# A change to a kernel

A Trainium2 kernel in Tile for eight cores. Each change is traced through the code before it is run; then its result is given, and at the end why.

## The inputs

From the reference program:

~~~python
kernel_name = 'mk_sandwich_d1_jaxref_r4_ffcc90'
~~~

The reference program's inputs, by name, type and shape, before any split over the cores:

~~~text
L0_attn_x: bfloat16 [4, 512, 512]
L0_attn_wq: bfloat16 [2048, 512]
L0_attn_wk: bfloat16 [512, 512]
L0_attn_wv: bfloat16 [512, 512]
L0_attn_wo: bfloat16 [512, 2048]
L0_attn_q_norm_w: bfloat16 [2048]
L0_attn_k_norm_w: bfloat16 [512]
L0_ffn_gate_w: bfloat16 [1408, 512]
L0_ffn_up_w: bfloat16 [1408, 512]
L0_ffn_down_w: bfloat16 [512, 1408]
L0_ffn_gate_s: bfloat16 [1408]
L0_ffn_up_s: bfloat16 [1408]
L0_ffn_down_s: bfloat16 [512]
~~~

## The kernel

This version passes the check below.

~~~python
import numpy as np
import concourse.bass as bass
import concourse.tile as tile
from concourse import mybir
from concourse.masks import make_identity
BF = mybir.dt.bfloat16
F32 = mybir.dt.float32
ALU = mybir.AluOpType
ACT = mybir.ActivationFunctionType
GROUPS = [list(range(8))]
JS = ("core_a", "core_b")
ALL = ("core_a", "core_b", "hbm")
NH = 32
ND = 4
NV = NH - ND
def decay_tables():
    s = np.arange(128)[:, None, None]
    off = np.array([0, 128, 256])[None, :, None]
    slope = (2.0 ** (-0.25 * np.arange(ND, NH)))[None, None, :]
    return np.exp(slope * (s - off - 64.0)).astype(np.float32)
def input_shard_spec():
    return {
        "L0_attn_x": (JS, None, None),
        "L0_attn_wq": (JS, "hbm"),
        "L0_attn_wk": (JS, "hbm"),
        "L0_attn_wv": (JS, "hbm"),
        "L0_attn_wo": ("hbm", JS),
        "L0_ffn_gate_w": (ALL, None),
        "L0_ffn_up_w": (ALL, None),
        "L0_ffn_gate_s": (ALL,),
        "L0_ffn_up_s": (ALL,),
        "L0_ffn_down_w": (ALL, None),
        "L0_ffn_down_s": (ALL,),
    }
def kernel(tc, ins, outs):
    nc = tc.nc
    out = outs[0]
    X = ins["L0_attn_x"]
    par = nc.sync.partition_id() % 2
    with (
        tc.sbuf_pool(name="const", bufs=1) as cp,
        tc.sbuf_pool(name="work", bufs=4) as wp,
        tc.psum_pool(name="ps", bufs=4) as pp,
    ):
        def bank(dtype=F32, cols=512, tag="s"):
            return pp.tile([128, cols], dtype, name="ps" + tag, tag=tag, bufs=4 if tag == "s" else 2)
        ident = cp.tile([128, 128], BF, name="ident")
        make_identity(nc, ident[:])
        ones = cp.tile([128, 128], BF, name="ones")
        nc.vector.memset(ones[:], 1.0)
        mhalf = cp.tile([128, 4], F32, name="mhalf")
        nc.vector.memset(mhalf[:], -0.5)
        half = cp.tile([128, 1], BF, name="half")
        nc.vector.memset(half[:], 0.5)
        wk_n = cp.tile([128, 256], BF, name="wk_n")
        nc.scalar.dma_start(out=wk_n[:], in_=ins["L0_attn_wk"][:, :])
        xs = cp.tile([128, 4, 512], BF, name="xs")
        nc.sync.dma_start(
            out=xs[:, 0:3, :],
            in_=X[0, bass.ds((1 - par) * 128, 384), :].rearrange("(t p) d -> p t d", p=128),
        )
        wq_n = cp.tile([128, 4, 256], BF, name="wq_n")
        wq_v = ins["L0_attn_wq"].rearrange("(h r d) m -> h d r m", h=2, r=4)
        for h in range(2):
            nc.scalar.dma_start(out=wq_n[64 * h:64 * h + 64], in_=wq_v[h])
        nc.sync.dma_start(out=xs[:, 3, :], in_=X[0, bass.ds(par * 128, 128), :])
        wv_n = cp.tile([128, 256], BF, name="wv_n")
        nc.scalar.dma_start(out=wv_n[:], in_=ins["L0_attn_wv"][:, :])
        table = nc.inline_tensor(
            np.stack([np.zeros((128, 1)), np.ones((128, 1))]).astype(np.float32), name="parity"
        )
        flag = cp.tile([128, 1], F32, name="flag")
        nc.sync.dma_start(
            out=flag[:], in_=table[bass.ds(par, 1), :, :].rearrange("a p o -> (a p) o")
        )
        ftab = nc.inline_tensor(decay_tables(), name="decays")
        fac = cp.tile([128, 3, NV], F32, name="fac")
        nc.sync.dma_start(out=fac[:], in_=ftab[:, :, :])
        wo_n = cp.tile([128, 2, 512], BF, name="wo_n")
        nc.scalar.dma_start(
            out=wo_n[:], in_=ins["L0_attn_wo"].rearrange("(t p) c -> p t c", p=128)
        )
        gun, sbc = [], []
        for nm in ("gate", "up"):
            w = ins[f"L0_ffn_{nm}_w"]
            t = cp.tile([128, 2, 512], BF, name=f"{nm}n")
            nc.sync.dma_start(out=t[:, 0], in_=w[0:128, :])
            nc.sync.dma_start(out=t[0:48, 1], in_=w[128:176, :])
            c = cp.tile([128, 176], BF, name=f"{nm}c")
            nc.sync.dma_start(out=c[:], in_=ins[f"L0_ffn_{nm}_s"].rearrange("(o p) -> o p", o=1).to_broadcast([128, 176]))
            gun.append(t)
            sbc.append(c)
        dn = cp.tile([64, 1408], BF, name="dn")
        nc.sync.dma_start(out=dn[:], in_=ins["L0_ffn_down_w"][:, :])
        dc = cp.tile([128, 64], BF, name="dc")
        nc.sync.dma_start(out=dc[:], in_=ins["L0_ffn_down_s"].rearrange("(o p) -> o p", o=1).to_broadcast([128, 64]))
        qn = cp.tile([32, 2, 64], BF, name="qn")
        kn = cp.tile([8, 2, 64], BF, name="kn")
        for i in range(2):
            nc.scalar.dma_start(
                out=qn[:, i, :], in_=ins["L0_attn_q_norm_w"].rearrange("(h d) -> h d", d=64)
            )
            nc.scalar.dma_start(
                out=kn[:, i, :], in_=ins["L0_attn_k_norm_w"].rearrange("(h d) -> h d", d=64)
            )
        sk = cp.tile([128, 256], BF, name="sk")
        sq = cp.tile([128, 1024], BF, name="sq")
        sv = cp.tile([128, 256], BF, name="sv")
        so = cp.tile([128, 1024], BF, name="so")
        sgu = cp.tile([128, 8, 176], BF, name="sgu")
        sd = cp.tile([128, 704], BF, name="sd")
        gk = cp.tile([128, 8, 256], BF, name="gk", tag="gk")
        gq = cp.tile([128, 8, 1024], BF, name="gq", tag="gq")
        gv = cp.tile([128, 8, 256], BF, name="gv", tag="gv")
        go = cp.tile([128, 8, 1024], BF, name="go")
        ggu = cp.tile([128, 8, 8, 176], BF, name="ggu")
        gd = cp.tile([128, 8, 704], BF, name="gd")
        pt = bank(BF, 1024)
        for k in range(2):
            nc.tensor.transpose(pt[:, 128 * k:128 * k + 128], wk_n[:, 128 * k:128 * k + 128], ident[:])
        nc.vector.tensor_copy(sk[:], pt[:, 0:256])
        pt = bank(BF, 1024)
        for k in range(2):
            for r in range(4):
                o = (4 * k + r) * 128
                nc.tensor.transpose(pt[:, o:o + 128], wq_n[:, r, 128 * k:128 * k + 128], ident[:])
        nc.vector.tensor_copy(sq[:, 0:512], pt[:, 0:512])
        nc.scalar.copy(sq[:, 512:1024], pt[:, 512:1024])
        pt = bank(BF, 1024)
        for k in range(2):
            nc.tensor.transpose(pt[:, 128 * k:128 * k + 128], wv_n[:, 128 * k:128 * k + 128], ident[:])
        nc.scalar.copy(sv[:], pt[:, 0:256])
        pt = bank(BF, 1024)
        for r in range(4):
            for t in range(2):
                o = (2 * r + t) * 128
                nc.tensor.transpose(pt[:, o:o + 128], wo_n[:, t, 128 * r:128 * r + 128], ident[:])
        nc.scalar.copy(so[:], pt[:])
        for i in range(2):
            pt = bank(BF, 1024)
            for lo, n in ((0, 128), (128, 48)):
                for k in range(4):
                    nc.tensor.transpose(
                        pt[:, k * 176 + lo:k * 176 + lo + n],
                        gun[i][0:n, lo // 128, 128 * k:128 * k + 128], ident[0:n, 0:n])
            pv = pt[:, 0:704].rearrange("p (k f) -> p k f", k=4)
            sb = sbc[i][:].unsqueeze(1).to_broadcast([128, 4, 176])
            if i == 0:
                nc.vector.tensor_tensor(sgu[:, 0:4, :], pv, sb, op=ALU.mult)
            else:
                nc.vector.scalar_tensor_tensor(sgu[:, 4:8, :], pv, 0.5, sb, op0=ALU.mult, op1=ALU.mult)
        pt = bank(BF, 1024)
        for m in range(11):
            nc.tensor.transpose(
                pt[:, 64 * m:64 * m + 64], dn[:, 128 * m:128 * m + 128], ident[0:64, 0:64]
            )
        nc.vector.tensor_tensor(
            sd[:].rearrange("p (m f) -> p m f", m=11), pt[:, 0:704].rearrange("p (m f) -> p m f", m=11),
            dc[:].unsqueeze(1).to_broadcast([128, 11, 64]), op=ALU.mult)
        pieces = [(gk, sk), (gq, sq), (gv, sv), (go, so), (ggu, sgu), (gd, sd)]
        with tc.collective(
            replica_groups=GROUPS, shared_outs=[g[:] for g, _ in pieces], sems=len(pieces)
        ) as cc:
            for (g, s), sem in zip(pieces, cc.sems):
                if g is ggu:
                    cc.remote_dma_broadcast_einops(g[:], s[:], remote_sem=sem, repeat="R p k f -> S p k R f")
                else:
                    cc.remote_dma_broadcast_einops(g[:], s[:], remote_sem=sem, repeat="R p f -> S p R f")
            for (g, s), sem in zip(pieces, cc.sems):
                cc.wait_inc(sem, 16, acquire=[g[:]])
        dist = cp.tile([128, 3, 128], F32, name="dist")
        nc.gpsimd.iota(dist[:], [[128, 3], [1, 128]], base=0, channel_multiplier=-1,
                       allow_small_or_imprecise_dtypes=True)
        nc.gpsimd.affine_select(out=dist[:], in_=dist[:], pattern=[[128, 3], [1, 128]], base=0,
                                channel_multiplier=-1, compare_op=ALU.is_ge, fill=1.0e6)
        nc.gpsimd.affine_select(out=dist[:], in_=dist[:], pattern=[[-128, 3], [-1, 128]], base=256,
                                channel_multiplier=1, compare_op=ALU.is_ge, fill=1.0e6)
        dec = cp.tile([128, 4, ND, 128], BF, name="dec")
        for h in range(ND):
            nc.scalar.activation(dec[:, 0:3, h, :], dist[:], ACT.Exp, scale=-(2.0 ** (-0.25 * h)))
        frep = cp.tile([128, 4, NV, 65], BF, name="frep", tag="frep")
        for u in range(3):
            nc.scalar.copy(frep[:, u], fac[:, u, :].unsqueeze(2).to_broadcast([128, NV, 65]))
        nc.vector.tensor_scalar(dec[:, 3], dec[:, 1], flag[:], None, op0=ALU.mult)
        nc.vector.tensor_scalar(frep[:, 3], frep[:, 1], flag[:], None, op0=ALU.mult)
        wcol = cp.tile([128, 4, 4], F32, name="wcol")
        pt = bank(BF, 1024)
        nc.tensor.transpose(pt[:, 0:32], qn[:].rearrange("h i d -> h (i d)"), ident[0:32, 0:32])
        nc.tensor.transpose(pt[:, 32:40], kn[:].rearrange("h i d -> h (i d)"), ident[0:8, 0:8])
        knt = cp.tile([128, 8], F32, name="knt")
        nc.vector.tensor_scalar(knt[:], pt[:, 32:40], 0.125, None, op0=ALU.mult)
        for h in range(2):
            sl = slice(64 * h, 64 * h + 64)
            qv = pt[sl, 0:32].rearrange("p (j h r) -> p j h r", j=4, h=2)[:, :, h, :]
            kv = knt[sl].rearrange("p (j h) -> p j h", h=2)[:, :, h:h + 1].to_broadcast([64, 4, 4])
            nc.vector.tensor_tensor(wcol[sl], qv, kv, op=ALU.mult)
        def stats(src, n, nm, eps):
            st = cp.tile([128, n, 6], F32, name=f"st{nm}")
            mv = cp.tile([128, n, 2], F32, name=f"mv{nm}")
            rs = cp.tile([128, n], F32, name=f"rs{nm}")
            for i in range(n):
                nc.vector.bn_stats(st[:, i, :], src[i])
                nc.vector.bn_aggr(mv[:, i, :], st[:, i, :])
            nc.vector.tensor_scalar(rs[:], mv[:, :, 1], eps, None, op0=ALU.add)
            nc.gpsimd.tensor_tensor(rs[:], rs[:], mhalf[:, 0:n], op=ALU.pow)
            return mv, rs
        st1 = cp.tile([128, 4, 6], F32, name="st1")
        mv1 = cp.tile([128, 4, 2], F32, name="mv1")
        nm1 = cp.tile([128, 4], F32, name="nm1")
        hT = cp.tile([128, 4, 512], BF, name="hT")
        for i in range(4):
            nc.vector.bn_stats(st1[:, i, :], xs[:, i, :])
            nc.vector.bn_aggr(mv1[:, i, :], st1[:, i, :])
            hn = wp.tile([128, 512], BF, name="hn", bufs=3)
            if i < 3:
                nc.vector.tensor_scalar(nm1[:, i:i + 1], mv1[:, i, 0:1], -1.0, None, op0=ALU.mult)
                nc.scalar.activation(hn[:], xs[:, i, :], ACT.Identity, bias=nm1[:, i:i + 1])
            else:
                nc.vector.tensor_scalar(hn[:], xs[:, i, :], mv1[:, i, 0:1], None, op0=ALU.subtract)
            pt = bank(BF, 1024)
            for k in range(4):
                nc.tensor.transpose(pt[:, 128 * k:128 * k + 128], hn[:, 128 * k:128 * k + 128], ident[:])
            nc.vector.tensor_copy(
                hT[:, :, 128 * i:128 * i + 128], pt[:, 0:512].rearrange("p (k t) -> p k t", k=4)
            )
        rs1 = cp.tile([128, 4], F32, name="rs1")
        ev1 = cp.tile([128, 4], F32, name="ev1")
        nc.vector.tensor_scalar(rs1[:], mv1[:, :, 1], 1e-5, None, op0=ALU.add)
        nc.vector.tensor_scalar(ev1[:], rs1[:], 1e-6, None, op0=ALU.mult)
        nc.gpsimd.tensor_tensor(rs1[:], rs1[:], mhalf[:], op=ALU.pow)
        blk = cp.tile([128, 2], BF, name="blk")
        nc.vector.memset(blk[:], 0.0)
        for h in range(2):
            nc.vector.memset(blk[64 * h:64 * h + 64, h:h + 1], 1.0)
        kT = cp.tile([128, 4, 512], BF, name="kT")
        ksq = cp.tile([128, 4, 512], BF, name="ksq", tag="C")
        for j in range(4):
            ps = bank()
            for kt in range(4):
                nc.tensor.matmul(
                    ps[:], lhsT=gk[:, 2 * j + kt // 2, 128 * (kt % 2):128 * (kt % 2) + 128],
                    rhs=hT[:, kt, :], start=kt == 0, stop=kt == 3)
            nc.scalar.activation(ksq[:, j, :], ps[:], ACT.Square)
            nc.vector.tensor_copy(kT[:, j, :], ps[:])
        hk = bank(tag="O")
        for t in range(4):
            for j in range(4):
                c = (t * 4 + j) * 2
                nc.tensor.matmul(hk[:, c:c + 2], lhsT=ksq[:, j, 128 * t:128 * t + 128],
                                 rhs=blk[:], start=True, stop=True)
        rk = cp.tile([128, 4], F32, name="rk")
        nc.vector.reduce_sum(rk[:], hk[:, 0:32].rearrange("p (t c) -> p t c", t=4),
                             axis=mybir.AxisListType.X)
        nc.vector.scalar_tensor_tensor(rk[:], rk[:], 1.0 / 512, ev1[:], op0=ALU.mult, op1=ALU.add)
        nc.gpsimd.tensor_tensor(rk[:], rk[:], mhalf[:], op=ALU.pow)
        qT = [[None] * 4 for _ in range(2)]
        def make_q(qt):
            qsq = cp.tile([128, 4, 512], BF, name=f"qsq{qt}", tag="A")
            qw = cp.tile([128, 4, 512], BF, name=f"qw{qt}", tag="B")
            hs = bank(tag="O")
            for j in range(4):
                ps = bank(tag="f")
                for r in range(4):
                    for kt in range(4):
                        o = ((kt % 2) * 4 + r) * 128
                        nc.tensor.matmul(
                            ps[:, 128 * r:128 * r + 128], lhsT=gq[:, 2 * j + kt // 2, o:o + 128],
                            rhs=hT[:, kt, 256 + 128 * qt:384 + 128 * qt], start=kt == 0, stop=kt == 3)
                nc.scalar.activation(qsq[:, j, :], ps[:], ACT.Square)
                nc.vector.tensor_tensor(
                    qw[:, j, :].rearrange("p (r t) -> p r t", r=4), ps[:].rearrange("p (r t) -> p r t", r=4),
                    wcol[:, j, :].unsqueeze(2).to_broadcast([128, 4, 128]), op=ALU.mult)
                for r in range(4):
                    c = (4 * j + r) * 2
                    nc.tensor.matmul(hs[:, c:c + 2], lhsT=qsq[:, j, 128 * r:128 * r + 128],
                                     rhs=blk[:], start=True, stop=True)
            rq = cp.tile([128, 1], F32, name=f"rq{qt}")
            nc.vector.reduce_sum(rq[:], hs[:, 0:32], axis=mybir.AxisListType.X)
            nc.vector.scalar_tensor_tensor(rq[:], rq[:], 1.0 / 2048, ev1[:, 2 + qt:3 + qt],
                                           op0=ALU.mult, op1=ALU.add)
            nc.gpsimd.tensor_tensor(rq[:], rq[:], mhalf[:, 0:1], op=ALU.pow)
            dg = cp.tile([128, 128], BF, name=f"dg{qt}")
            nc.vector.tensor_scalar(dg[:], ident[:], rq[:], None, op0=ALU.mult)
            sp = bank(tag="O")
            nc.tensor.matmul(sp[:, 0:128], lhsT=ones[:], rhs=dg[:], start=True, stop=True)
            rqb = cp.tile([128, 128], BF, name=f"rqb{qt}")
            nc.vector.tensor_copy(rqb[:], sp[:, 0:128])
            for j in range(4):
                t = cp.tile([128, 512], BF, name=f"qT{qt}{j}")
                nc.vector.tensor_tensor(
                    t[:].rearrange("p (r t) -> p r t", r=4),
                    qw[:, j, :].rearrange("p (r t) -> p r t", r=4),
                    rqb[:].unsqueeze(1).to_broadcast([128, 4, 128]), op=ALU.mult)
                qT[qt][j] = t
        V = [cp.tile([128, 8, 65], BF, name=f"V{i}") for i in range(4)]
        for i in range(4):
            nc.gpsimd.memset(V[i][:, :, 64:65], 1.0)
        gv_v = gv[:].rearrange("p (j x) f -> p j x f", x=2)
        def make_v(i):
            ps = bank(tag="f")
            for kt in range(4):
                nc.tensor.matmul(
                    ps[:], lhsT=hT[:, kt, 128 * i:128 * i + 128],
                    rhs=gv_v[:, :, kt // 2, 128 * (kt % 2):128 * (kt % 2) + 128],
                    start=kt == 0, stop=kt == 3)
            nc.scalar.activation(V[i][:, :, 0:64], ps[:].rearrange("p (g d) -> p g d", g=8),
                                 ACT.Copy, scale=rs1[:, i:i + 1])
        def scale_v(slot, u):
            t = cp.tile([128, NV, 65], BF, name=f"vd{slot}{u}")
            n = NV // 4
            nc.vector.tensor_tensor(
                t[:].rearrange("p (g r) d -> p g r d", r=4),
                V[slot][:, ND // 4:8, :].unsqueeze(2).to_broadcast([128, n, 4, 65]),
                frep[:, u].rearrange("p (g r) d -> p g r d", r=4), op=ALU.mult)
            return t
        UNITS = (((0, 2), (1, 1), (2, 0)), ((3, 0), (0, 3)))
        aT_all = cp.tile([128, 2, 16, 128], BF, name="aT")
        a_t = [cp.tile([128, 2048], BF, name=f"a{qt}", tag=("gk", "gv")[qt]) for qt in range(2)]
        aT = [aT_all[:, qt] for qt in range(2)]
        def attention(qt):
            vd = [scale_v(slot, u) for slot, u in UNITS[qt]]
            for j in range(4):
                probs = [[], []]
                for n, (slot, u) in enumerate(UNITS[qt]):
                    es = []
                    for h in range(2):
                        sl = slice(64 * h, 64 * h + 64)
                        ps = bank()
                        nc.tensor.matmul(
                            ps[:], lhsT=kT[sl, j, 128 * slot:128 * slot + 128],
                            rhs=qT[qt][j][sl, :], start=True, stop=True)
                        es.append(ps)
                    for h in range(2):
                        g = 2 * j + h
                        p = wp.tile([128, 512], BF, name="p", bufs=12)
                        nc.scalar.activation(p[:], es[h][:], ACT.Exp, scale=rk[:, slot:slot + 1])
                        if 4 * g < ND:
                            nc.vector.tensor_tensor(
                                p[:], p[:], dec[:, u, 4 * g:4 * g + 4, :].rearrange("p r t -> p (r t)"),
                                op=ALU.mult)
                        elif u in (0, 2):
                            sgn = 1 if u == 0 else -1
                            pv = p[:].rearrange("p (r t) -> p r t", r=4)
                            nc.gpsimd.affine_select(
                                out=pv, in_=pv, pattern=[[0, 4], [sgn, 128]], base=0,
                                channel_multiplier=-sgn, compare_op=ALU.is_ge, fill=0.0)
                        probs[h].append(p)
                for h in range(2):
                    g = 2 * j + h
                    O = bank(tag="O")
                    for r in range(4):
                        for n, (slot, u) in enumerate(UNITS[qt]):
                            head = 4 * g + r
                            rhs = V[slot][:, g, :] if head < ND else vd[n][:, head - ND, :]
                            nc.tensor.matmul(
                                O[:, 65 * r:65 * r + 65], lhsT=probs[h][n][:, 128 * r:128 * r + 128],
                                rhs=rhs, start=n == 0, stop=n == len(UNITS[qt]) - 1)
                    Ov = O[:, 0:260].rearrange("p (r c) -> p r c", c=65)
                    rc = wp.tile([128, 4, 1], F32, name="rc", bufs=3)
                    nc.vector.reciprocal(rc[:], Ov[:, :, 64:65])
                    nc.vector.tensor_tensor(
                        a_t[qt][:, 256 * g:256 * g + 256].rearrange("p (r d) -> p r d", r=4),
                        Ov[:, :, 0:64], rc[:].to_broadcast([128, 4, 64]), op=ALU.mult)
                pt = bank(BF, 1024, tag="f")
                for i in range(4):
                    nc.tensor.transpose(pt[:, 128 * i:128 * i + 128],
                                        a_t[qt][:, 512 * j + 128 * i:512 * j + 128 * i + 128], ident[:])
                nc.vector.tensor_copy(aT[qt][:, 4 * j:4 * j + 4, :],
                                      pt[:, 0:512].rearrange("p (i t) -> p i t", i=4))
        go_v = go[:].rearrange("p s (r f) -> p s r f", r=4)
        ggu_v = ggu[:].rearrange("p k s f -> p k (s f)")
        x1 = cp.tile([128, 2, 512], F32, name="x1", tag="C")
        fin = cp.tile([128, 2, 512], BF, name="fin", tag="T2")
        hd = cp.tile([128, 2, 11, 128], BF, name="hd", tag="frep")
        def mean_rstd(src, nm):
            st = cp.tile([128, 6], F32, name=f"st{nm}")
            mv = cp.tile([128, 2], F32, name=f"mv{nm}")
            rs = cp.tile([128, 1], F32, name=f"rs{nm}")
            nc.vector.bn_stats(st[:], src)
            nc.vector.bn_aggr(mv[:], st[:])
            nc.vector.tensor_scalar(rs[:], mv[:, 1:2], 1e-5, None, op0=ALU.add)
            nc.gpsimd.tensor_tensor(rs[:], rs[:], mhalf[:, 0:1], op=ALU.pow)
            return mv[:, 0:1], rs[:]
        def add_norm(dst, src, add, nm):
            m, rs = mean_rstd(src, nm)
            t = wp.tile([128, 512], F32, name="t", bufs=2)
            nc.vector.tensor_scalar(t[:], src, m, None, op0=ALU.subtract)
            nc.vector.scalar_tensor_tensor(dst, t[:], rs, add, op0=ALU.mult, op1=ALU.add)
        h2T = [cp.tile([128, 4, 128], BF, name=f"h2T{qt}") for qt in range(2)]
        def proj(qt):
            y = bank(tag="f")
            for i in range(16):
                nc.tensor.matmul(y[:], lhsT=aT[qt][:, i, :],
                                 rhs=go_v[:, 2 * (i // 4):2 * (i // 4) + 2, i % 4, :],
                                 start=i == 0, stop=i == 15)
            add_norm(x1[:, qt, :], y[:], xs[:, 2 + qt, :], f"2{qt}")
            m, rs = mean_rstd(x1[:, qt, :], f"3{qt}")
            hn = wp.tile([128, 512], BF, name="hn", bufs=3)
            nc.vector.tensor_scalar(hn[:], x1[:, qt, :], m, None, op0=ALU.subtract)
            dg = cp.tile([128, 128], BF, name=f"dh{qt}")
            nc.vector.tensor_scalar(dg[:], ident[:], rs, None, op0=ALU.mult)
            pt = bank(tag="f")
            for k in range(4):
                nc.tensor.matmul(pt[:, 128 * k:128 * k + 128], lhsT=hn[:, 128 * k:128 * k + 128],
                                 rhs=dg[:], start=True, stop=True)
            nc.vector.tensor_copy(h2T[qt][:], pt[:].rearrange("p (k t) -> p k t", k=4))
        def ffn(qt):
            for m0 in range(0, 11, 2):
                n = min(2, 11 - m0)
                ps = bank(tag="f")
                for gu in range(2):
                    for e in range(n):
                        for k in range(4):
                            o = (2 * gu + e) * 128
                            nc.tensor.matmul(
                                ps[:, o:o + 128],
                                lhsT=ggu_v[:, 4 * gu + k, 128 * (m0 + e):128 * (m0 + e) + 128],
                                rhs=h2T[qt][:, k, :], start=k == 0, stop=k == 3)
                th = wp.tile([128, 256], F32, name="th", bufs=3)
                c = 128 * n
                nc.scalar.activation(th[:, 0:c], ps[:, 0:c], ACT.Tanh, scale=0.5)
                nc.vector.scalar_tensor_tensor(th[:, 0:c], th[:, 0:c], 1.0, ps[:, 0:c],
                                               op0=ALU.add, op1=ALU.mult)
                nc.vector.tensor_tensor(
                    hd[:, qt, m0:m0 + n, :].rearrange("p m t -> p (m t)"), th[:, 0:c],
                    ps[:, 256:256 + c], op=ALU.mult)
            y = bank(tag="f")
            for m in range(11):
                nc.tensor.matmul(y[:], lhsT=hd[:, qt, m, :],
                                 rhs=gd[:, :, 64 * m:64 * m + 64], start=m == 0, stop=m == 10)
            add_norm(fin[:, qt, :], y[:], x1[:, qt, :], f"4{qt}")
        make_q(0)
        for i in range(3):
            make_v(i)
        attention(0)
        make_q(1)
        make_v(3)
        attention(1)
        proj(0)
        proj(1)
        ffn(0)
        ffn(1)
        allo = cp.tile([128, 2, 8, 512], BF, name="allo", tag="gq")
        with tc.collective(replica_groups=GROUPS, shared_outs=[allo[:]], sems=2) as cc:
            for qt in range(2):
                cc.remote_dma_broadcast_einops(
                    allo[:, qt], fin[:, qt, :], remote_sem=cc.sems[qt], repeat="R p f -> S p R f")
            for qt in range(2):
                cc.wait_inc(cc.sems[qt], 16, acquire=[allo[:, qt]])
        al_v = allo[:].rearrange("p q (j x) f -> p q j x f", x=2)
        for qt in range(2):
            for x in range(2):
                row = (3 - x) * 128 if qt == 0 else x * 128
                eng = nc.sync if x == 0 else nc.scalar
                eng.dma_start(out=out[:, row:row + 128, :].rearrange("j p f -> p j f"),
                              in_=al_v[:, qt, :, x, :])
~~~

## The check

Each version is built for the chip and then run in the instruction-level simulator with its race detector on. The run must end, and the outputs must be finite and agree with the reference within bounds. A version can fail by a data race, a semaphore race, a deadlock, NaN or inf, wrong values, a read of memory that it has not written, or a refusal by the build. The simulator fills memory that was never written with NaN and refuses most reads of bytes that still belong to an earlier tile. Tile gives a tile its slot at its first write; tiles of one tag take their slots in the order in which the code first writes them, while other ready work may be reordered; a deadlock over slots is found when the kernel is built.

## Change 1, to the kernel above

~~~diff
--- before.py
+++ after.py
@@ -9,6 +9,7 @@
 ACT = mybir.ActivationFunctionType
 GROUPS = [list(range(8))]
 JS = ("core_a", "core_b")
+ENG = mybir.EngineType
 ALL = ("core_a", "core_b", "hbm")
 NH = 32
 ND = 4
@@ -50,8 +51,8 @@
         nc.vector.memset(ones[:], 1.0)
         mhalf = cp.tile([128, 4], F32, name="mhalf")
         nc.vector.memset(mhalf[:], -0.5)
-        half = cp.tile([128, 1], BF, name="half")
-        nc.vector.memset(half[:], 0.5)
+        warm = cp.tile([128, 1], F32, name="warm")
+        nc.scalar.activation(warm[:], mhalf[:, 0:1], ACT.Exp)
         wk_n = cp.tile([128, 256], BF, name="wk_n")
         nc.scalar.dma_start(out=wk_n[:], in_=ins["L0_attn_wk"][:, :])
         xs = cp.tile([128, 4, 512], BF, name="xs")
@@ -66,6 +67,35 @@
         nc.sync.dma_start(out=xs[:, 3, :], in_=X[0, bass.ds(par * 128, 128), :])
         wv_n = cp.tile([128, 256], BF, name="wv_n")
         nc.scalar.dma_start(out=wv_n[:], in_=ins["L0_attn_wv"][:, :])
+        wo_n = cp.tile([128, 2, 512], BF, name="wo_n")
+        nc.scalar.dma_start(
+            out=wo_n[:], in_=ins["L0_attn_wo"].rearrange("(t p) c -> p t c", p=128)
+        )
+        qn = cp.tile([32, 2, 64], BF, name="qn")
+        kn = cp.tile([8, 2, 64], BF, name="kn")
+        nc.sync.dma_start(
+            out=qn[:], in_=ins["L0_attn_q_norm_w"].rearrange("(h o d) -> h o d", o=1, d=64)
+            .to_broadcast([32, 2, 64]))
+        nc.sync.dma_start(
+            out=kn[:], in_=ins["L0_attn_k_norm_w"].rearrange("(h o d) -> h o d", o=1, d=64)
+            .to_broadcast([8, 2, 64]))
+        gun, sbc = [], []
+        for nm in ("gate", "up"):
+            t = cp.tile([88, 2, 512], BF, name=f"{nm}n")
+            nc.sync.dma_start(out=t[:], in_=ins[f"L0_ffn_{nm}_w"].rearrange("(t p) d -> p t d", t=2))
+            c = cp.tile([128, 176], BF, name=f"{nm}c")
+            nc.sync.dma_start(
+                out=c[:], in_=ins[f"L0_ffn_{nm}_s"].rearrange("(o p) -> o p", o=1).to_broadcast([128, 176]))
+            gun.append(t)
+            sbc.append(c)
+        dn = cp.tile([64, 1408], BF, name="dn")
+        nc.sync.dma_start(out=dn[:], in_=ins["L0_ffn_down_w"][:, :])
+        dc = cp.tile([128, 64], BF, name="dc")
+        nc.sync.dma_start(
+            out=dc[:], in_=ins["L0_ffn_down_s"].rearrange("(o p) -> o p", o=1).to_broadcast([128, 64]))
+        ftab = nc.inline_tensor(decay_tables(), name="decays")
+        fac = cp.tile([128, 3, NV], F32, name="fac")
+        nc.sync.dma_start(out=fac[:], in_=ftab[:, :, :])
         table = nc.inline_tensor(
             np.stack([np.zeros((128, 1)), np.ones((128, 1))]).astype(np.float32), name="parity"
         )
@@ -73,36 +103,6 @@
         nc.sync.dma_start(
             out=flag[:], in_=table[bass.ds(par, 1), :, :].rearrange("a p o -> (a p) o")
         )
-        ftab = nc.inline_tensor(decay_tables(), name="decays")
-        fac = cp.tile([128, 3, NV], F32, name="fac")
-        nc.sync.dma_start(out=fac[:], in_=ftab[:, :, :])
-        wo_n = cp.tile([128, 2, 512], BF, name="wo_n")
-        nc.scalar.dma_start(
-            out=wo_n[:], in_=ins["L0_attn_wo"].rearrange("(t p) c -> p t c", p=128)
-        )
-        gun, sbc = [], []
-        for nm in ("gate", "up"):
-            w = ins[f"L0_ffn_{nm}_w"]
-            t = cp.tile([128, 2, 512], BF, name=f"{nm}n")
-            nc.sync.dma_start(out=t[:, 0], in_=w[0:128, :])
-            nc.sync.dma_start(out=t[0:48, 1], in_=w[128:176, :])
-            c = cp.tile([128, 176], BF, name=f"{nm}c")
-            nc.sync.dma_start(out=c[:], in_=ins[f"L0_ffn_{nm}_s"].rearrange("(o p) -> o p", o=1).to_broadcast([128, 176]))
-            gun.append(t)
-            sbc.append(c)
-        dn = cp.tile([64, 1408], BF, name="dn")
-        nc.sync.dma_start(out=dn[:], in_=ins["L0_ffn_down_w"][:, :])
-        dc = cp.tile([128, 64], BF, name="dc")
-        nc.sync.dma_start(out=dc[:], in_=ins["L0_ffn_down_s"].rearrange("(o p) -> o p", o=1).to_broadcast([128, 64]))
-        qn = cp.tile([32, 2, 64], BF, name="qn")
-        kn = cp.tile([8, 2, 64], BF, name="kn")
-        for i in range(2):
-            nc.scalar.dma_start(
-                out=qn[:, i, :], in_=ins["L0_attn_q_norm_w"].rearrange("(h d) -> h d", d=64)
-            )
-            nc.scalar.dma_start(
-                out=kn[:, i, :], in_=ins["L0_attn_k_norm_w"].rearrange("(h d) -> h d", d=64)
-            )
         sk = cp.tile([128, 256], BF, name="sk")
         sq = cp.tile([128, 1024], BF, name="sq")
         sv = cp.tile([128, 256], BF, name="sv")
@@ -115,74 +115,111 @@
         go = cp.tile([128, 8, 1024], BF, name="go")
         ggu = cp.tile([128, 8, 8, 176], BF, name="ggu")
         gd = cp.tile([128, 8, 704], BF, name="gd")
-        pt = bank(BF, 1024)
-        for k in range(2):
-            nc.tensor.transpose(pt[:, 128 * k:128 * k + 128], wk_n[:, 128 * k:128 * k + 128], ident[:])
-        nc.vector.tensor_copy(sk[:], pt[:, 0:256])
-        pt = bank(BF, 1024)
-        for k in range(2):
-            for r in range(4):
-                o = (4 * k + r) * 128
-                nc.tensor.transpose(pt[:, o:o + 128], wq_n[:, r, 128 * k:128 * k + 128], ident[:])
-        nc.vector.tensor_copy(sq[:, 0:512], pt[:, 0:512])
-        nc.scalar.copy(sq[:, 512:1024], pt[:, 512:1024])
-        pt = bank(BF, 1024)
-        for k in range(2):
-            nc.tensor.transpose(pt[:, 128 * k:128 * k + 128], wv_n[:, 128 * k:128 * k + 128], ident[:])
-        nc.scalar.copy(sv[:], pt[:, 0:256])
-        pt = bank(BF, 1024)
-        for r in range(4):
+        st1 = cp.tile([128, 4, 6], F32, name="st1")
+        mv1 = cp.tile([128, 4, 2], F32, name="mv1")
+        nm1 = cp.tile([128, 4], F32, name="nm1")
+        hT = cp.tile([128, 4, 512], BF, name="hT")
+        rs1 = cp.tile([128, 4], F32, name="rs1")
+        ev1 = cp.tile([128, 4], F32, name="ev1")
+        kT = cp.tile([128, 4, 512], BF, name="kT")
+        ksq = cp.tile([128, 4, 512], BF, name="ksq", tag="C")
+        blk = cp.tile([128, 2], BF, name="blk")
+        nc.vector.memset(blk[:], 0.0)
+        for h in range(2):
+            nc.vector.memset(blk[64 * h:64 * h + 64, h:h + 1], 1.0)
+        rk = cp.tile([128, 4], F32, name="rk")
+        pieces = [(gk, sk), (gq, sq), (gv, sv), (go, so), (ggu, sgu), (gd, sd)]
+        with (
+            tc.collective(
+                replica_groups=GROUPS, shared_outs=[g[:] for g, _ in pieces], sems=len(pieces)
+            ) as cc,
+            tc.manual_schedule(engines={ENG.PE, ENG.DVE, ENG.Activation}),
+        ):
+            def gather(n):
+                g, src = pieces[n]
+                cc.remote_dma_broadcast_einops(
+                    g[:], src[:], remote_sem=cc.sems[n],
+                    repeat="R p k f -> S p k R f" if g is ggu else "R p f -> S p R f")
+            def transposes(blocks):
+                pt = bank(BF, 1024)
+                for o, src in blocks:
+                    p, n = src.shape[0], src.shape[1]
+                    nc.tensor.transpose(pt[0:n, o:o + p], src, ident[0:p, 0:p])
+                return pt
+            pt = transposes([(128 * k, wk_n[:, 128 * k:128 * k + 128]) for k in range(2)])
+            nc.vector.tensor_copy(sk[:], pt[:, 0:256])
+            gather(0)
+            for k in range(2):
+                pt = transposes([(128 * r, wq_n[:, r, 128 * k:128 * k + 128]) for r in range(4)])
+                if k == 0:
+                    nc.vector.tensor_copy(sq[:, 0:512], pt[:, 0:512])
+                else:
+                    nc.scalar.copy(sq[:, 512:1024], pt[:, 0:512])
+            gather(1)
+            pt = transposes([(128 * k, wv_n[:, 128 * k:128 * k + 128]) for k in range(2)])
+            nc.scalar.copy(sv[:], pt[:, 0:256])
+            gather(2)
+            hn = []
+            for i in range(4):
+                hn.append(wp.tile([128, 512], BF, name="hn", bufs=4))
+            def flip(i):
+                pt = transposes([(128 * k, hn[i][:, 128 * k:128 * k + 128]) for k in range(4)])
+                copy = nc.vector.tensor_copy if i > 1 else nc.scalar.copy
+                copy(hT[:, :, 128 * i:128 * i + 128], pt[:, 0:512].rearrange("p (k t) -> p k t", k=4))
+            for i in range(4):
+                nc.vector.bn_stats(st1[:, i, :], xs[:, i, :])
+                nc.vector.bn_aggr(mv1[:, i, :], st1[:, i, :])
+                if i < 3:
+                    nc.vector.tensor_scalar(nm1[:, i:i + 1], mv1[:, i, 0:1], -1.0, None, op0=ALU.mult)
+                    nc.scalar.activation(hn[i][:], xs[:, i, :], ACT.Identity, bias=nm1[:, i:i + 1])
+                else:
+                    nc.vector.tensor_scalar(hn[i][:], xs[:, i, :], mv1[:, i, 0:1], None, op0=ALU.subtract)
+            for i in range(4):
+                flip(i)
+            nc.vector.tensor_scalar(rs1[:], mv1[:, :, 1], 1e-5, None, op0=ALU.add)
+            nc.vector.tensor_scalar(ev1[:], rs1[:], 1e-6, None, op0=ALU.mult)
+            nc.gpsimd.tensor_tensor(rs1[:], rs1[:], mhalf[:], op=ALU.pow)
             for t in range(2):
-                o = (2 * r + t) * 128
-                nc.tensor.transpose(pt[:, o:o + 128], wo_n[:, t, 128 * r:128 * r + 128], ident[:])
-        nc.scalar.copy(so[:], pt[:])
-        for i in range(2):
-            pt = bank(BF, 1024)
-            for lo, n in ((0, 128), (128, 48)):
-                for k in range(4):
-                    nc.tensor.transpose(
-                        pt[:, k * 176 + lo:k * 176 + lo + n],
-                        gun[i][0:n, lo // 128, 128 * k:128 * k + 128], ident[0:n, 0:n])
-            pv = pt[:, 0:704].rearrange("p (k f) -> p k f", k=4)
-            sb = sbc[i][:].unsqueeze(1).to_broadcast([128, 4, 176])
-            if i == 0:
-                nc.vector.tensor_tensor(sgu[:, 0:4, :], pv, sb, op=ALU.mult)
-            else:
-                nc.vector.scalar_tensor_tensor(sgu[:, 4:8, :], pv, 0.5, sb, op0=ALU.mult, op1=ALU.mult)
-        pt = bank(BF, 1024)
-        for m in range(11):
-            nc.tensor.transpose(
-                pt[:, 64 * m:64 * m + 64], dn[:, 128 * m:128 * m + 128], ident[0:64, 0:64]
-            )
-        nc.vector.tensor_tensor(
-            sd[:].rearrange("p (m f) -> p m f", m=11), pt[:, 0:704].rearrange("p (m f) -> p m f", m=11),
-            dc[:].unsqueeze(1).to_broadcast([128, 11, 64]), op=ALU.mult)
-        pieces = [(gk, sk), (gq, sq), (gv, sv), (go, so), (ggu, sgu), (gd, sd)]
-        with tc.collective(
-            replica_groups=GROUPS, shared_outs=[g[:] for g, _ in pieces], sems=len(pieces)
-        ) as cc:
-            for (g, s), sem in zip(pieces, cc.sems):
-                if g is ggu:
-                    cc.remote_dma_broadcast_einops(g[:], s[:], remote_sem=sem, repeat="R p k f -> S p k R f")
+                pt = transposes([(256 * r + 128 * t, wo_n[:, t, 128 * r:128 * r + 128]) for r in range(4)])
+                nc.scalar.copy(
+                    so[:].rearrange("p (r t f) -> p r t f", r=4, t=2)[:, :, t, :],
+                    pt[:, 0:1024].rearrange("p (r t f) -> p r t f", r=4, t=2)[:, :, t, :])
+            gather(3)
+            for j in range(4):
+                ps = bank()
+                for kt in range(4):
+                    nc.tensor.matmul(
+                        ps[:], lhsT=gk[:, 2 * j + kt // 2, 128 * (kt % 2):128 * (kt % 2) + 128],
+                        rhs=hT[:, kt, :], start=kt == 0, stop=kt == 3)
+                nc.scalar.activation(ksq[:, j, :], ps[:], ACT.Square)
+                nc.vector.tensor_copy(kT[:, j, :], ps[:])
+            for i in range(2):
+                pt = transposes([(k * 176 + 88 * t, gun[i][:, t, 128 * k:128 * k + 128])
+                                 for t in range(2) for k in range(4)])
+                pv = pt[:, 0:704].rearrange("p (k f) -> p k f", k=4)
+                sb = sbc[i][:].unsqueeze(1).to_broadcast([128, 4, 176])
+                if i == 0:
+                    nc.vector.tensor_tensor(sgu[:, 0:4, :], pv, sb, op=ALU.mult)
                 else:
-                    cc.remote_dma_broadcast_einops(g[:], s[:], remote_sem=sem, repeat="R p f -> S p R f")
-            for (g, s), sem in zip(pieces, cc.sems):
-                cc.wait_inc(sem, 16, acquire=[g[:]])
-        dist = cp.tile([128, 3, 128], F32, name="dist")
-        nc.gpsimd.iota(dist[:], [[128, 3], [1, 128]], base=0, channel_multiplier=-1,
-                       allow_small_or_imprecise_dtypes=True)
-        nc.gpsimd.affine_select(out=dist[:], in_=dist[:], pattern=[[128, 3], [1, 128]], base=0,
-                                channel_multiplier=-1, compare_op=ALU.is_ge, fill=1.0e6)
-        nc.gpsimd.affine_select(out=dist[:], in_=dist[:], pattern=[[-128, 3], [-1, 128]], base=256,
-                                channel_multiplier=1, compare_op=ALU.is_ge, fill=1.0e6)
-        dec = cp.tile([128, 4, ND, 128], BF, name="dec")
-        for h in range(ND):
-            nc.scalar.activation(dec[:, 0:3, h, :], dist[:], ACT.Exp, scale=-(2.0 ** (-0.25 * h)))
-        frep = cp.tile([128, 4, NV, 65], BF, name="frep", tag="frep")
-        for u in range(3):
-            nc.scalar.copy(frep[:, u], fac[:, u, :].unsqueeze(2).to_broadcast([128, NV, 65]))
-        nc.vector.tensor_scalar(dec[:, 3], dec[:, 1], flag[:], None, op0=ALU.mult)
-        nc.vector.tensor_scalar(frep[:, 3], frep[:, 1], flag[:], None, op0=ALU.mult)
+                    nc.vector.scalar_tensor_tensor(sgu[:, 4:8, :], pv, 0.5, sb, op0=ALU.mult, op1=ALU.mult)
+            gather(4)
+            pt = transposes([(64 * m, dn[:, 128 * m:128 * m + 128]) for m in range(11)])
+            nc.vector.tensor_tensor(
+                sd[:].rearrange("p (m f) -> p m f", m=11), pt[:, 0:704].rearrange("p (m f) -> p m f", m=11),
+                dc[:].unsqueeze(1).to_broadcast([128, 11, 64]), op=ALU.mult)
+            gather(5)
+            for n, (g, _) in enumerate(pieces):
+                cc.wait_inc(cc.sems[n], 16, acquire=[g[:]])
+        hk = bank(tag="f")
+        for t in range(4):
+            for j in range(4):
+                c = (t * 4 + j) * 2
+                nc.tensor.matmul(hk[:, c:c + 2], lhsT=ksq[:, j, 128 * t:128 * t + 128],
+                                 rhs=blk[:], start=True, stop=True)
+        nc.vector.reduce_sum(rk[:], hk[:, 0:32].rearrange("p (t c) -> p t c", t=4),
+                             axis=mybir.AxisListType.X)
+        nc.vector.scalar_tensor_tensor(rk[:], rk[:], 1.0 / 512, ev1[:], op0=ALU.mult, op1=ALU.add)
+        nc.gpsimd.tensor_tensor(rk[:], rk[:], mhalf[:], op=ALU.pow)
         wcol = cp.tile([128, 4, 4], F32, name="wcol")
         pt = bank(BF, 1024)
         nc.tensor.transpose(pt[:, 0:32], qn[:].rearrange("h i d -> h (i d)"), ident[0:32, 0:32])
@@ -194,70 +231,10 @@
             qv = pt[sl, 0:32].rearrange("p (j h r) -> p j h r", j=4, h=2)[:, :, h, :]
             kv = knt[sl].rearrange("p (j h) -> p j h", h=2)[:, :, h:h + 1].to_broadcast([64, 4, 4])
             nc.vector.tensor_tensor(wcol[sl], qv, kv, op=ALU.mult)
-        def stats(src, n, nm, eps):
-            st = cp.tile([128, n, 6], F32, name=f"st{nm}")
-            mv = cp.tile([128, n, 2], F32, name=f"mv{nm}")
-            rs = cp.tile([128, n], F32, name=f"rs{nm}")
-            for i in range(n):
-                nc.vector.bn_stats(st[:, i, :], src[i])
-                nc.vector.bn_aggr(mv[:, i, :], st[:, i, :])
-            nc.vector.tensor_scalar(rs[:], mv[:, :, 1], eps, None, op0=ALU.add)
-            nc.gpsimd.tensor_tensor(rs[:], rs[:], mhalf[:, 0:n], op=ALU.pow)
-            return mv, rs
-        st1 = cp.tile([128, 4, 6], F32, name="st1")
-        mv1 = cp.tile([128, 4, 2], F32, name="mv1")
-        nm1 = cp.tile([128, 4], F32, name="nm1")
-        hT = cp.tile([128, 4, 512], BF, name="hT")
-        for i in range(4):
-            nc.vector.bn_stats(st1[:, i, :], xs[:, i, :])
-            nc.vector.bn_aggr(mv1[:, i, :], st1[:, i, :])
-            hn = wp.tile([128, 512], BF, name="hn", bufs=3)
-            if i < 3:
-                nc.vector.tensor_scalar(nm1[:, i:i + 1], mv1[:, i, 0:1], -1.0, None, op0=ALU.mult)
-                nc.scalar.activation(hn[:], xs[:, i, :], ACT.Identity, bias=nm1[:, i:i + 1])
-            else:
-                nc.vector.tensor_scalar(hn[:], xs[:, i, :], mv1[:, i, 0:1], None, op0=ALU.subtract)
-            pt = bank(BF, 1024)
-            for k in range(4):
-                nc.tensor.transpose(pt[:, 128 * k:128 * k + 128], hn[:, 128 * k:128 * k + 128], ident[:])
-            nc.vector.tensor_copy(
-                hT[:, :, 128 * i:128 * i + 128], pt[:, 0:512].rearrange("p (k t) -> p k t", k=4)
-            )
-        rs1 = cp.tile([128, 4], F32, name="rs1")
-        ev1 = cp.tile([128, 4], F32, name="ev1")
-        nc.vector.tensor_scalar(rs1[:], mv1[:, :, 1], 1e-5, None, op0=ALU.add)
-        nc.vector.tensor_scalar(ev1[:], rs1[:], 1e-6, None, op0=ALU.mult)
-        nc.gpsimd.tensor_tensor(rs1[:], rs1[:], mhalf[:], op=ALU.pow)
-        blk = cp.tile([128, 2], BF, name="blk")
-        nc.vector.memset(blk[:], 0.0)
-        for h in range(2):
-            nc.vector.memset(blk[64 * h:64 * h + 64, h:h + 1], 1.0)
-        kT = cp.tile([128, 4, 512], BF, name="kT")
-        ksq = cp.tile([128, 4, 512], BF, name="ksq", tag="C")
-        for j in range(4):
-            ps = bank()
-            for kt in range(4):
-                nc.tensor.matmul(
-                    ps[:], lhsT=gk[:, 2 * j + kt // 2, 128 * (kt % 2):128 * (kt % 2) + 128],
-                    rhs=hT[:, kt, :], start=kt == 0, stop=kt == 3)
-            nc.scalar.activation(ksq[:, j, :], ps[:], ACT.Square)
-            nc.vector.tensor_copy(kT[:, j, :], ps[:])
-        hk = bank(tag="O")
-        for t in range(4):
-            for j in range(4):
-                c = (t * 4 + j) * 2
-                nc.tensor.matmul(hk[:, c:c + 2], lhsT=ksq[:, j, 128 * t:128 * t + 128],
-                                 rhs=blk[:], start=True, stop=True)
-        rk = cp.tile([128, 4], F32, name="rk")
-        nc.vector.reduce_sum(rk[:], hk[:, 0:32].rearrange("p (t c) -> p t c", t=4),
-                             axis=mybir.AxisListType.X)
-        nc.vector.scalar_tensor_tensor(rk[:], rk[:], 1.0 / 512, ev1[:], op0=ALU.mult, op1=ALU.add)
-        nc.gpsimd.tensor_tensor(rk[:], rk[:], mhalf[:], op=ALU.pow)
         qT = [[None] * 4 for _ in range(2)]
         def make_q(qt):
             qsq = cp.tile([128, 4, 512], BF, name=f"qsq{qt}", tag="A")
             qw = cp.tile([128, 4, 512], BF, name=f"qw{qt}", tag="B")
-            hs = bank(tag="O")
             for j in range(4):
                 ps = bank(tag="f")
                 for r in range(4):
@@ -270,6 +247,8 @@
                 nc.vector.tensor_tensor(
                     qw[:, j, :].rearrange("p (r t) -> p r t", r=4), ps[:].rearrange("p (r t) -> p r t", r=4),
                     wcol[:, j, :].unsqueeze(2).to_broadcast([128, 4, 128]), op=ALU.mult)
+            hs = bank(tag="f")
+            for j in range(4):
                 for r in range(4):
                     c = (4 * j + r) * 2
                     nc.tensor.matmul(hs[:, c:c + 2], lhsT=qsq[:, j, 128 * r:128 * r + 128],
@@ -281,7 +260,7 @@
             nc.gpsimd.tensor_tensor(rq[:], rq[:], mhalf[:, 0:1], op=ALU.pow)
             dg = cp.tile([128, 128], BF, name=f"dg{qt}")
             nc.vector.tensor_scalar(dg[:], ident[:], rq[:], None, op0=ALU.mult)
-            sp = bank(tag="O")
+            sp = bank(tag="f")
             nc.tensor.matmul(sp[:, 0:128], lhsT=ones[:], rhs=dg[:], start=True, stop=True)
             rqb = cp.tile([128, 128], BF, name=f"rqb{qt}")
             nc.vector.tensor_copy(rqb[:], sp[:, 0:128])
@@ -388,18 +367,18 @@
             nc.vector.scalar_tensor_tensor(dst, t[:], rs, add, op0=ALU.mult, op1=ALU.add)
         h2T = [cp.tile([128, 4, 128], BF, name=f"h2T{qt}") for qt in range(2)]
         def proj(qt):
-            y = bank(tag="f")
+            y = bank(tag="f" if qt == 0 else "s")
             for i in range(16):
                 nc.tensor.matmul(y[:], lhsT=aT[qt][:, i, :],
                                  rhs=go_v[:, 2 * (i // 4):2 * (i // 4) + 2, i % 4, :],
                                  start=i == 0, stop=i == 15)
             add_norm(x1[:, qt, :], y[:], xs[:, 2 + qt, :], f"2{qt}")
             m, rs = mean_rstd(x1[:, qt, :], f"3{qt}")
-            hn = wp.tile([128, 512], BF, name="hn", bufs=3)
+            hn = wp.tile([128, 512], BF, name="hn", bufs=4)
             nc.vector.tensor_scalar(hn[:], x1[:, qt, :], m, None, op0=ALU.subtract)
             dg = cp.tile([128, 128], BF, name=f"dh{qt}")
             nc.vector.tensor_scalar(dg[:], ident[:], rs, None, op0=ALU.mult)
-            pt = bank(tag="f")
+            pt = bank()
             for k in range(4):
                 nc.tensor.matmul(pt[:, 128 * k:128 * k + 128], lhsT=hn[:, 128 * k:128 * k + 128],
                                  rhs=dg[:], start=True, stop=True)
@@ -407,7 +386,7 @@
         def ffn(qt):
             for m0 in range(0, 11, 2):
                 n = min(2, 11 - m0)
-                ps = bank(tag="f")
+                ps = bank()
                 for gu in range(2):
                     for e in range(n):
                         for k in range(4):
@@ -424,17 +403,34 @@
                 nc.vector.tensor_tensor(
                     hd[:, qt, m0:m0 + n, :].rearrange("p m t -> p (m t)"), th[:, 0:c],
                     ps[:, 256:256 + c], op=ALU.mult)
-            y = bank(tag="f")
+            y = bank(tag="O")
             for m in range(11):
                 nc.tensor.matmul(y[:], lhsT=hd[:, qt, m, :],
                                  rhs=gd[:, :, 64 * m:64 * m + 64], start=m == 0, stop=m == 10)
             add_norm(fin[:, qt, :], y[:], x1[:, qt, :], f"4{qt}")
+        dist = cp.tile([128, 3, 128], F32, name="dist")
+        nc.gpsimd.iota(dist[:], [[128, 3], [1, 128]], base=0, channel_multiplier=-1,
+                       allow_small_or_imprecise_dtypes=True)
+        nc.gpsimd.affine_select(out=dist[:], in_=dist[:], pattern=[[128, 3], [1, 128]], base=0,
+                                channel_multiplier=-1, compare_op=ALU.is_ge, fill=1.0e6)
+        nc.gpsimd.affine_select(out=dist[:], in_=dist[:], pattern=[[-128, 3], [-1, 128]], base=256,
+                                channel_multiplier=1, compare_op=ALU.is_ge, fill=1.0e6)
+        dec = cp.tile([128, 4, ND, 128], BF, name="dec")
+        frep = cp.tile([128, 4, NV, 65], BF, name="frep", tag="frep")
         make_q(0)
+        for u in (2, 1, 0):
+            for q in range(4):
+                sl = slice(7 * q, 7 * q + 7)
+                nc.gpsimd.tensor_copy(frep[:, u, sl], fac[:, u, sl].unsqueeze(2).to_broadcast([128, 7, 65]))
+        for h in range(ND):
+            nc.scalar.activation(dec[:, 0:3, h, :], dist[:], ACT.Exp, scale=-(2.0 ** (-0.25 * h)))
         for i in range(3):
             make_v(i)
         attention(0)
         make_q(1)
         make_v(3)
+        nc.vector.tensor_scalar(dec[:, 3], dec[:, 1], flag[:], None, op0=ALU.mult)
+        nc.vector.tensor_scalar(frep[:, 3], frep[:, 1], flag[:], None, op0=ALU.mult)
         attention(1)
         proj(0)
         proj(1)
~~~

### Trace

1. Hunks in diff order.
- `ENG = mybir.EngineType` is a new alias.
- `half` becomes `warm`, [128,1] F32, written by an ACT Exp.
- The loads of `wo_n`, `qn`, `kn`, the gate, up and down weights, `fac` and `flag` move. `gun` tiles become [88,2,512], and `qn`/`kn` become broadcast DMAs.
- The staging transposes, the layer norm of x, the K projection and the sends go into one collective under `manual_schedule` for PE, DVE and Activation.
- `hk`, `hs` and `sp` go from tag `O` to `f`; `hs` is allocated after the Q loop.
- `proj` and `ffn` banks change tags, and `hn` gets bufs=4.
- `dist`, `dec` and `frep` move behind the collective. The `frep` fill goes to GpSimd in slices of 7, and the `u=3` entries come after `make_v(3)`.

2. Names and loads. Does anything still read `half` or `stats`? No printed line does. `warm` reads `mhalf[:, 0:1]`, which was memset just before, and nobody reads `warm`. `qn`: the source viewed as [32,1,64] broadcasts to [32,2,64], the same bytes as two copies. A DMA source may repeat. `kn` is the same with 8 rows.

3. Gate and up shapes. 176 = 2 * 88, so row 88t+p lands in `t[p, t]`. A transpose source is [88,128], giving `pt[0:128, o:o+88]` with o = 176k + 88t. The first o is 0, a middle one (t=0, k=2) is 352, and the last (t=1, k=3) is 616, ending at 704. The result holds columns k*176+f, as the scales expect. Counts and starts are even, so each 2-byte pair is an aligned word, which is what the Trainium skill's PSUM page asks of 2-byte transposes. All of [0,704) is written before `pt[:, 0:704]` is read.

4. Other transposes. `wk_n` fills [0,256) and is read there. `wq_n` uses one bank for each k, filling [0,512); k=0 goes to `sq[:, 0:512]` and k=1 to `sq[:, 512:1024]`, as before. For `wo_n` with t=0 the offsets are 0, 256, 512, 768; with t=1 they are 128, 384, 640, 896. Does the copy read unwritten gaps? The view indexes `[:, :, t, :]`, exactly the blocks written, and after t=1 `so` is full. `dn`: 11 blocks of 64 fill [0,704).

5. Banks. Tag `s` has 4 slots, `O` 2 and `f` 2, each 2 KiB: 8 banks. Can ordered PE lock on `s`? Each `transposes` result is copied out by a later DVE or ACT line that needs only that bank and earlier work. The fifth bank reuses the first, whose copy precedes it. In `make_q`, `ps` cycles through the two `f` slots for j=0..3 with its readers right behind it; then `hs` follows, then `sp`. No printed line there holds an `f` bank while waiting for two later ones. `hn`: four tiles in four slots, all written before the first `flip`; each flip reads its own tile.

6. Gathered data. `gather(0)` issues `cc.remote_dma_broadcast_einops(g[:], src[:], remote_sem=cc.sems[n], ...)` for `gk`. Who announces that all eight shares of `gk` have landed? The pattern `"R p f -> S p R f"` puts one share per sending core into `gk[:, R, :]`. The announcement is `cc.wait_inc(cc.sems[n], 16, acquire=[g[:]])`, and its loop stands after `gather(5)`, at the end of the block.

7. The K projection stands between `gather(3)` and `gather(4)`. Its lines are `lhsT=gk[:, 2 * j + kt // 2, 128 * (kt % 2):...]` with `rhs=hT[:, kt, :]`.
- j=0, kt=0 and 1 read shard 0; kt=2 and 3 read shard 1.
- j=2 reads shards 4 and 5; j=3 ends on shard 7.
Every core therefore reads shares sent by the seven others.

8. Does some other edge order these reads? `hT` comes from `xs`, which is local. The banks wait for local evacuations. `manual_schedule` fixes PE order, so the matmuls follow the wo transposes, but PE order says nothing about another core's DMA. A dependency on this core's own `gather(0)` would cover at most what this core sent; core 5's share into this core's `gk[:, 5]` is announced only through `cc.sems[0]`. The Trainium skill's DMA page says that data has landed only once the full semaphore increment has arrived. The wait for it comes after the matmuls in code order, so dependencies taken in that order cannot make them wait for it. In the removed code `for (g, s), sem in zip(pieces, cc.sems): cc.wait_inc(...)` stood before the K loop, so the move has lost the wait.

9. What does the read meet? If a share has landed, the read is right by timing alone and unordered against the remote write. If not, PE reads bytes never written, and the remote write later lands on bytes already read. In both cases a remote write and a PE read of the same SBUF bytes have no edge between them. A hang does not follow, since PE does not wait at this point and the later sends do not need K to be correct.

10. Remaining places. `ksq` and `kT` are read after the block, but inherit the fault. `gq`, `gv`, `go`, `ggu` and `gd` are first read in `make_q`, `make_v`, `proj` and `ffn`, after their waits. `frep` with u=2,1,0 is filled in slices [7q, 7q+7), q=0..3, ending at 28 = NV, before `scale_v` in `attention(0)`. GpSimd reads and writes only SBUF there. `frep[:, 3]` and `dec[:, 3]` are written before `attention(1)`, the only user of u=3. `hd` shares tag `frep` and is first written in `ffn`, after those reads. `proj(1)` and `ffn` keep within the 4 `s` slots, and `y` in `ffn` takes `O` after attention has released it.

11. Weighing. The shapes, tags and other gathers close. The reads of `gk` ahead of `cc.wait_inc(cc.sems[0], 16, ...)` are unordered with seven remote writers on every schedule. A read of unwritten bytes, or NaN, depends on arrival time and is the next likeliest report. How the builder treats a shared output read before its acquire is not printed. The forecast is a data race on `gk`.

Verdict before the run: it fails with a data race (chance of passing: 4 in 100).

### Result

The version failed with a data race.

~~~text
concourse.bass_interp.WorkerRaceCondition: Worker process crashed during simulation: 1 (exit code 1), 3 (exit code 1), 4 (exit code 1), 5 (exit code 1), 6 (exit code 1), 7 (exit code 1), 8 (exit code 1)
Worker 1 raised bass_rust.RaceCondition: Multi-core race on gk_154: prior op issued by core 0, current op issued by core 0 (detected on core 0)
READ(gk_154) without proper synchronization with prior op WRITE(gk_154) that updates collective_0_88 to 6, but this READ only waited on collective_0_88 >= 0.
Prior Instruction I-182 :  PL RemoteDMABroadcastHostgenTriggerAnt wait:S[monotonic_255]>=R[Pool_monotonic_255_cnt] out=[dt.bfloat16@gk_154_set:[[2048, 128], [1, 2048]]] in=[dt.bfloat16@sk_148_set:[[256, 128], [1, 256]]] contiguous_bytes=512 remote_sem=101 remote_sem_name=collective_0_88 local_sem_update=SyncUpdate(sync_type='semaphore', id=122, ant_name='DMAHOSTGEN1_88', update_mode='sem-add-imm', update_value=16, update_reg=None) src_stride_d=0 src_stride_i=262144 src_stride_j=0 dst_stride_s=512 dst_stride_i=262144 dst_stride_j=0 dim_i=128 dim_j=1 dst_shared=False cce=0 cce_dtype=0 replica_gr [cut]
Current Instruction I-1835 :  PE Ldweights wait:S[DMAHOSTGEN1_88]>=16 in=[dt.bfloat16@gk_154_set:[[2048, 128], [1, 128]]] tile_size=(128, 128) tile_position=(0, 0)  layer=timed_kernel
Prior Instruction Traceback:
File "kernel.py", line 151, in kernel
gather(0)
File "kernel.py", line 140, in gather
cc.remote_dma_broadcast_einops(
~~~

## Trying a fix

Steps 6 to 8 found it: the PE `Ldweights` of `gk_154` waited only for the local `DMAHOSTGEN1_88` >= 16 and for `collective_0_88` >= 0, while core 0's send brings that count to 6. The announcement of 16 must precede the K loop; the other gathers are read after theirs.

~~~diff
--- before.py
+++ after.py
@@ -186,4 +186,5 @@
                     pt[:, 0:1024].rearrange("p (r t f) -> p r t f", r=4, t=2)[:, :, t, :])
             gather(3)
+            cc.wait_inc(cc.sems[0], 16, acquire=[gk[:]])
             for j in range(4):
                 ps = bank()
@@ -209,5 +210,5 @@
                 dc[:].unsqueeze(1).to_broadcast([128, 11, 64]), op=ALU.mult)
             gather(5)
-            for n, (g, _) in enumerate(pieces):
+            for n, (g, _) in enumerate(pieces[1:], 1):
                 cc.wait_inc(cc.sems[n], 16, acquire=[g[:]])
         hk = bank(tag="f")
~~~

Every K matmul now follows the acquire of `gk`, so it waits for all eight shares, and slot 0 is still announced once. By default `cc.wait_inc` itself holds no engine. PE now waits before the gate, up and down transposes, but `gather(0)` needs `sk` and nothing of the K loop, and precedes that wait on every core, so no cycle shows. The remaining risk is a fault in a later phase that the early crash hid; the build itself already went through. Chance of passing: 88 in 100.

The patched version passed the check.

The pass confirms that declaring the count of slot 0 ahead of the K loop orders the reads of `gk`; the patched version was not run on a chip. It cures the fault. Both hunks ran together, so neither is proven alone. The staging order, the overlap with later sends and the rest of the change stay. PE does wait for all shares before the gate and up transposes.

## Why change 1 failed

The rule comes from the tools: by default `cc.wait_inc` runs nothing. It declares that a semaphore will gain a count, and this core's accesses of the `acquire=` buffers later in code order wait for it, while earlier ones do not. Before the change, the loop that declared all six counts stood ahead of the K loop, and that protected these lines.

The pair in the message is this core's own send and read. The read did wait on that send's local semaphore, and the pair is still reported: only the count on `collective_0_88` orders a read after the shares landing in `gk`, those of the seven peers included.

On a chip, PE can load weights that have not arrived and give wrong values (not run).

The trace in hindsight. The forecast was right. Steps 6 to 8 decided it: the late `cc.wait_inc`, the K reads before it, and no other edge to the peers' shares.

Step 9 is false in "PE does not wait at this point": the message gives the PE read a wait, raised by this core's own send. Step 8 had allowed for such an edge. Step 9 holds in that no hang follows.

The result settles the doubt in step 11 about how the builder treats a shared output read before its acquire: the build accepts it, and in this run the simulator reports a race. Step 8 rested on a guess about dependencies following code order; that held, and the patched version passes with the declaration for `gk` moved ahead of the reads and no other order added.

Step 1 is false in saying that `dist`, `dec` and `frep` move behind the collective: they already stood behind it, and they move on to just around `make_q(0)`; the verdict does not rest on this. The shard, offset and semaphore counts of steps 3, 4, 6 and 7 recount correctly.

To carry over. When compute is moved inside a collective block to overlap later sends, check that the `cc.wait_inc` naming each gathered buffer in `acquire=` stands in the code before this core's first read of that buffer, and before any write of it that must follow the shares.
